# A change to a kernel

A Trainium2 kernel in Tile for eight cores. Each change is traced through the code before it is run; then its result is given, and at the end why.

## The inputs

From the reference program:

~~~python
kernel_name = 'mk_recurrent_d1_jaxref_r4_32292f'
~~~

The reference program's inputs, by name, type and shape, before any split over the cores:

~~~text
L0_attn_x: bfloat16 [1, 4096, 256]
L0_attn_ln_gamma: bfloat16 [256]
L0_attn_ln_beta: bfloat16 [256]
L0_attn_W_up: bfloat16 [256, 256]
L0_attn_b_up: bfloat16 [256]
L0_attn_conv_w: bfloat16 [128, 1, 3]
L0_attn_conv_b: bfloat16 [128]
L0_attn_W_delta: bfloat16 [128, 128]
L0_attn_b_delta: bfloat16 [128]
L0_attn_W_B: bfloat16 [128, 64]
L0_attn_W_C: bfloat16 [128, 64]
L0_attn_A_log: bfloat16 [128, 64]
L0_attn_D: bfloat16 [128]
L0_attn_W_down: bfloat16 [128, 256]
L0_attn_b_down: bfloat16 [256]
L0_ffn_gate: bfloat16 [256, 8]
L0_ffn_experts_w1: bfloat16 [8, 256, 1024]
L0_ffn_experts_w2: bfloat16 [8, 1024, 256]
L0_ffn_experts_w3: bfloat16 [8, 256, 1024]
~~~

## The kernel

This version passes the check below. Lines that stand in the diff are not repeated here, as marked.

~~~python
import numpy as np
import ml_dtypes
from contextlib import ExitStack
from concourse import mybir, bass
F = mybir.dt.float32
B = mybir.dt.bfloat16
U32 = mybir.dt.uint32
A = mybir.ActivationFunctionType
O = mybir.AluOpType
ET = mybir.EngineType
G = [list(range(8))]
CAP = 160
NE = 8
BF = ml_dtypes.bfloat16
EPS = 1e-5
def input_shard_spec():
    return {"L0_attn_A_log": (("core_a", "core_b", "hbm"), None)}
def _consts():
    ident = np.eye(128)
# ... lines 20 to 39 stand in the diff
    ).astype(np.float32)
    cf_d = nc.inline_tensor(fconst, name="cf32")
    mask_np = np.ones((8, 128), np.float32)
    mask_np[0] = 0
    mask_d = nc.inline_tensor(mask_np, name="hmask")
# ... lines 45 to 55 stand in the diff
        nc.vector.memset(xt[:, 1, :], 0.0)
        nc.vector.memset(xt[:, 5, :], 0.0)
        xr = x[0].rearrange("(p r q) h -> r q p h", p=4, r=8, q=128)
        xq = x[0].rearrange("(t q) h -> t q h", q=128)
        xh = x[0, 7 * 128:31 * 128].rearrange("(p r q) h -> r p q h", p=3, r=8, q=128)
        nc.sync.dma_start(out=xt[:, 0, :], in_=xr[bass.ds(pid, 1), :, 0, :].rearrange("o q h -> (o q) h"))
        nc.sync.dma_start(out=xt[0:2, 1, :], in_=xq[bass.ds((pid + 31) % 32, 1), 126:128, :].rearrange("o q h -> (o q) h"))
        nc.sync.dma_start(out=xt[:, 2:5, :], in_=xr[bass.ds(pid, 1), :, 1:4, :].rearrange("o q p h -> (o q) p h"))
        for p in range(3):
            nc.sync.dma_start(out=xt[2 * p:2 * p + 2, 5, :], in_=xh[bass.ds(pid, 1), p, 126:128, :].rearrange("o q h -> (o q) h"))
        hm = cp.tile([128, 1], F, name="hm")
        nc.sync.dma_start(out=hm[:], in_=mask_d[bass.ds(pid, 1), :].rearrange("o q -> q o"))
        wup = tp.tile([128, 2, 256], B, name="wup")
        nc.scalar.dma_start(out=wup[:], in_=ins["L0_attn_W_up"].rearrange("(k p) d -> p k d", p=128))
        gam = cp.tile([128, 2], B, name="gam")
        bet = cp.tile([128, 2], B, name="bet")
        bup = cp.tile([128, 2], B, name="bup")
        nc.scalar.dma_start(out=gam[:], in_=ins["L0_attn_ln_gamma"].rearrange("(k p) -> p k", p=128))
        nc.scalar.dma_start(out=bet[:], in_=ins["L0_attn_ln_beta"].rearrange("(k p) -> p k", p=128))
        nc.scalar.dma_start(out=bup[:], in_=ins["L0_attn_b_up"].rearrange("(k p) -> p k", p=128))
        cf = cp.tile([128, 138], F, name="cf")
        nc.gpsimd.dma_start(out=cf[:], in_=cf_d[:, :])
        identf = cf[:, 0:128]
        iota8 = cf[:, 128:136]
        slotid = cf[:, 136:138]
        vec = cp.tile([128, 6], B, name="vec")
        nc.scalar.dma_start(out=vec[:, 0:3], in_=ins["L0_attn_conv_w"].rearrange("d o k -> d (o k)"))
        for i, nm in enumerate(("L0_attn_conv_b", "L0_attn_b_delta", "L0_attn_D")):
            (nc.gpsimd if i else nc.scalar).dma_start(out=vec[:, 3 + i:4 + i], in_=ins[nm].rearrange("(p o) -> p o", o=1))
        wdl = cp.tile([128, 128], B, name="wdl")
        nc.gpsimd.dma_start(out=wdl[:], in_=ins["L0_attn_W_delta"][:, :])
        wb2 = cp.tile([128, 2, 64], B, name="wb2")
# ... lines 88 to 101 stand in the diff
        nc.sync.dma_start(out=alog[:], in_=ins["L0_attn_A_log"].rearrange("(j dd) n -> j (dd n)", dd=2))
        w1t, w3t, w2t = {}, {}, {}
        def load_w(e):
            w1t[e] = wp.tile([128, 2, 1024], B, name="w1", tag="w1")
            w3t[e] = wp.tile([128, 2, 1024], B, name="w3", tag="w3")
            w2t[e] = wp.tile([128, 8, 256], B, name="w2", tag="w2")
            nc.sync.dma_start(out=w1t[e][:], in_=ins["L0_ffn_experts_w1"][e].rearrange("(k p) i -> p k i", p=128))
            nc.sync.dma_start(out=w3t[e][:], in_=ins["L0_ffn_experts_w3"][e].rearrange("(k p) i -> p k i", p=128))
            nc.sync.dma_start(out=w2t[e][:], in_=ins["L0_ffn_experts_w2"][e].rearrange("(c p) h -> p c h", p=128))
        eps = cp.tile([128, 2], F, name="eps")
        nc.vector.memset(eps[:, 0:1], EPS)
        nc.vector.memset(eps[:, 1:2], EPS * EPS)
        for h in (wb2, wc2):
            nc.gpsimd.tensor_copy(out=h[:, 1, :], in_=h[:, 0, :])
        st6 = cp.tile([128, 6, 6], F, name="st6")
        mv = cp.tile([128, 6, 2], F, name="mv")
        lnw = cp.tile([128, 6], F, name="lnw")
        rs12 = cp.tile([128, 6], F, name="rs12")
        nb12 = cp.tile([128, 6], F, name="nb12")
        yn = tp.tile([128, 6, 256], F, name="yn")
        def ln(s0, s1):
            sl = slice(s0, s1)
# ... lines 124 to 135 stand in the diff
        wupg = cp.tile([128, 2, 256], B, name="wupg")
        for k in range(2):
            nc.vector.tensor_scalar(out=wupg[:, k, :], in0=wup[:, k, :], scalar1=gamf[:, k:k + 1], scalar2=None, op0=O.mult)
        pm = ps.tile([128, 2], F, name="pm", tag="M")
        for c in range(2):
            for k in range(2):
                nc.tensor.matmul(pm[:, c:c + 1], lhsT=wup[:, k, c * 128:(c + 1) * 128], rhs=bet[:, k:k + 1], start=k == 0, stop=k == 1)
        bias_up = cp.tile([128, 2], F, name="bias_up")
        nc.vector.tensor_tensor(out=bias_up[:], in0=pm[:], in1=bup[:], op=O.add)
        nc.vector.tensor_copy(out=vf[:], in_=vec[:])
        yn32 = tp.tile([128, 2, 4, 128], F, name="yn32")
        ub = cp.tile([128, 4, 128], B, name="ub")
# ... lines 148 to 154 stand in the diff
                for i, s in enumerate(slots):
                    nc.tensor.transpose(yT[k][:, i, 2:130], yn[:, s, k * 128:(k + 1) * 128], identf)
            ynb = cp.tile([128, 2, n, 130], B, name=f"ynb{g}")
# ... lines 158 to 163 stand in the diff
            lf = tp.tile([128, n, 130], F, name=f"lf{g}")
            nc.vector.tensor_scalar(out=lf[:], in0=lp[:], scalar1=bias_up[:, 0:1], scalar2=None, op0=O.add)
            if g == 0:
                nc.vector.tensor_scalar(out=lf[:, 0, 0:2], in0=lf[:, 0, 0:2], scalar1=hm[:], scalar2=None, op0=O.mult)
            c1 = tp.tile([128, n, 128], F, name=f"c1{g}")
            nc.vector.tensor_scalar(out=c1[:], in0=lf[:, :, 2:130], scalar1=vf[:, 2:3], scalar2=vf[:, 3:4], op0=O.mult, op1=O.add)
            nc.vector.scalar_tensor_tensor(out=c1[:], in0=lf[:, :, 1:129], scalar=vf[:, 1:2], in1=c1[:], op0=O.mult, op1=O.add)
            nc.vector.scalar_tensor_tensor(out=c1[:], in0=lf[:, :, 0:128], scalar=vf[:, 0:1], in1=c1[:], op0=O.mult, op1=O.add)
            eu = tp.tile([128, n, 128], F, name=f"eu{g}")
            nc.vector.tensor_scalar(out=eu[:], in0=c1[:], scalar1=-80.0, scalar2=None, op0=O.max)
            nc.scalar.activation(out=eu[:], in_=eu[:], func=A.Exp, scale=-1.0)
            nc.scalar.activation(out=eu[:], in_=eu[:], func=A.Ln, bias=1.0)
# ... lines 176 to 186 stand in the diff
            nc.scalar.activation(out=az[:], in_=az[:], func=A.Exp, scale=-1.0)
            nc.scalar.activation(out=az[:], in_=az[:], func=A.Ln, bias=1.0)
            dlf = tp.tile([128, n, 128], F, name=f"dlf{g}")
            nc.vector.tensor_scalar(out=dlf[:], in0=zd[:], scalar1=vf[:, 4:5], scalar2=0.0, op0=O.add, op1=O.max)
            b2l = tp.tile([128, n, 128], B, name=f"b2l{g}")
            nc.vector.tensor_copy(out=b2l[:], in_=bps[:])
            c2l = tp.tile([128, n, 128], B, name=f"c2l{g}")
            nc.scalar.activation(out=c2l[:], in_=cps[:], func=A.Copy)
            nc.vector.tensor_tensor(out=dlf[:], in0=dlf[:], in1=az[:], op=O.add)
            dul = tp.tile([128, n, 128], B, name=f"dul{g}")
            nc.vector.tensor_tensor(out=dul[:], in0=dlf[:], in1=u, op=O.mult)
# ... lines 198 to 236 stand in the diff
        rstd1 = cp.tile([128, 6], F, name="rstd1")
        std2 = cp.tile([128, 6], F, name="std2")
        nc.scalar.activation(out=lnv[:], in_=mv[:, :, 1], func=A.Ln, bias=eps[:, 0:1])
        nc.scalar.activation(out=rstd1[:], in_=lnv[:], func=A.Exp, scale=-0.5)
        nc.scalar.activation(out=std2[:], in_=lnw[:], func=A.Exp, scale=0.5)
        nc.vector.tensor_tensor(out=std2[:], in0=std2[:], in1=rstd1[:], op=O.mult)
        TS = [0, 2, 3, 4]
        lg = ps.tile([128, 4, 8], F, name="lg", tag="M")
        for p in range(4):
            for k in range(2):
                nc.tensor.matmul(lg[:, p, :], lhsT=yn32[:, k, p], rhs=gtf[:, k, :], start=k == 0, stop=k == 1)
        L = cp.tile([128, 4, 8], F, name="L")
        for p in range(4):
            nc.vector.tensor_scalar(out=L[:, p, :], in0=lg[:, p, :], scalar1=std2[:, TS[p]:TS[p] + 1], scalar2=None, op0=O.mult)
        m8 = cp.tile([128, 4, 8], F, name="m8")
        ix = cp.tile([128, 4, 8], U32, name="ix")
        for p in range(4):
            nc.vector.max(out=m8[:, p, :], in_=L[:, p, :])
            nc.vector.max_index(out=ix[:, p, :], in_max=m8[:, p, :], in_values=L[:, p, :])
        ixf = cp.tile([128, 4, 2], F, name="ixf")
        nc.vector.tensor_copy(out=ixf[:], in_=ix[:, :, 0:2])
        oh = [cp.tile([128, 4, 8], F, name=f"oh{i}") for i in range(2)]
        i8b = iota8.unsqueeze(1).broadcast_to((128, 4, 8))
        for i in range(2):
            nc.vector.tensor_tensor(out=oh[i][:], in0=i8b, in1=ixf[:, :, i:i + 1].broadcast_to((128, 4, 8)), op=O.is_equal)
        sel = cp.tile([128, 4, 8], B, name="sel")
        nc.vector.tensor_tensor(out=sel[:], in0=oh[0][:], in1=oh[1][:], op=O.add)
        dm = cp.tile([128, 4], F, name="dm")
        nc.vector.tensor_tensor(out=dm[:], in0=m8[:, :, 1], in1=m8[:, :, 0], op=O.subtract)
        w12 = cp.tile([128, 2, 4], F, name="w12")
        e2 = cp.tile([128, 4], F, name="e2")
        nc.scalar.activation(out=e2[:], in_=dm[:], func=A.Exp)
        nc.vector.tensor_scalar(out=w12[:, 0, :], in0=e2[:], scalar1=1.0, scalar2=None, op0=O.add)
        nc.vector.reciprocal(out=w12[:, 0, :], in_=w12[:, 0, :])
        nc.vector.tensor_tensor(out=w12[:, 1, :], in0=e2[:], in1=w12[:, 0, :], op=O.mult)
        for i in range(2):
            nc.vector.tensor_tensor(out=oh[i][:], in0=oh[i][:], in1=w12[:, i, :].unsqueeze(2).broadcast_to((128, 4, 8)), op=O.mult)
        tokw = cp.tile([128, 4, 8], F, name="tokw")
        nc.vector.tensor_tensor(out=tokw[:], in0=oh[0][:], in1=oh[1][:], op=O.add)
        pp = ps.tile([128, 4, 8], F, name="pp", tag="M")
        for p in range(4):
            for p2 in range(p + 1):
                nc.tensor.matmul(pp[:, p, :], lhsT=tri if p2 == p else ones, rhs=sel[:, p2, :], start=p2 == 0, stop=p2 == p)
        pos = cp.tile([128, 4, 8], F, name="pos")
        nc.vector.scalar_tensor_tensor(out=pos[:], in0=pp[:], scalar=1.0, in1=sel[:], op0=O.add, op1=O.mult)
        nc.vector.tensor_scalar(out=pos[:], in0=pos[:], scalar1=-1.0, scalar2=None, op0=O.add)
        posd = dp.tile([32, 128], B, name="posd")
        ptp = ps.tile([32, 128], F, name="ptp", tag="M")
# ... lines 285 to 293 stand in the diff
        for p in range(4):
            s = TS[p]
            nc.vector.tensor_scalar(out=xnb[:, p, :], in0=xt[:, s, :], scalar1=rstd1[:, s:s + 1], scalar2=nb1[:, s:s + 1], op0=O.mult, op1=O.add)
        tokwb = cp.tile([128, 4, 8], B, name="tokwb")
        nc.vector.tensor_copy(out=tokwb[:], in_=tokw[:])
        sr = cp.tile([128, 4, 128], B, name="sr")
        us = cp.tile([128, 4, 128], B, name="us")
        def right():
            rp = ps.tile([128, 4, 128], F, name="rp", tag="Gp", bufs=4)
            for g, (a, b) in enumerate(((0, 1), (1, 4))):
                for k in range(2):
                    nc.tensor.matmul(rp[:, a:b, :], lhsT=wupg[:, k, 128:256], rhs=yb[g][:, k, :, 2:130], start=k == 0, stop=k == 1)
            nc.scalar.activation(out=sr[:], in_=rp[:], func=A.Silu, bias=bias_up[:, 1:2])
# ... lines 307 to 314 stand in the diff
        def gather(e):
            P = sp.tile([128, 4, CAP], B, name="P", tag="P", bufs=2)
            for p in range(4):
                nc.vector.tensor_scalar(out=P[:, p, :], in0=iota, scalar1=pos[:, p, e:e + 1], scalar2=None, op0=O.is_equal)
            xgp = ps.tile([128, 2, CAP], F, name="xgp", tag="Gp", bufs=4)
            for hk in range(2):
                for p in range(4):
# ... lines 322 to 328 stand in the diff
                nc.tensor.matmul(wsp[:, 0:1], lhsT=P[:, p, 0:128], rhs=tokwb[:, p, e:e + 1], start=p == 0, stop=p == 3)
            for p in range(4):
                nc.tensor.matmul(wsp[:, 1:2], lhsT=P4[:, p].rearrange("p a b -> p (a b)"), rhs=tokwb[:, p, e:e + 1], start=p == 0, stop=p == 3)
            nc.vector.tensor_copy(out=wsf[:, e, :], in_=wsp[:])
            hid[e] = sp.tile([128, 8, CAP], B, name="hid", tag="hid", bufs=2)
        def unit(e, i):
            ics = UN[i]
            n = len(ics)
            gp = ps.tile([128, 3, CAP], F, name="gp", tag="Gp", bufs=4)
            up = ps.tile([128, 3, CAP], F, name="up", tag="Gp", bufs=4)
            for dst, w in ((gp, w1t[e]), (up, w3t[e])):
                for a, ic in enumerate(ics):
                    for k in range(2):
                        nc.tensor.matmul(dst[:, a, :], lhsT=w[:, k, ic * 128:(ic + 1) * 128], rhs=xg[e][:, k, :], start=k == 0, stop=k == 1)
            sg = sp.tile([128, 3, CAP], B, name="sg", tag="sg", bufs=2)
            nc.scalar.activation(out=sg[:, 0:n], in_=gp[:, 0:n], func=A.Silu)
            nc.vector.tensor_tensor(out=hid[e][:, ics[0]:ics[0] + n, :], in0=sg[:, 0:n], in1=up[:, 0:n], op=O.mult)
        def down(e):
            ep = ps.tile([128, 256], F, name="ep", tag="M")
            for ic in range(8):
                nc.tensor.matmul(ep[:], lhsT=hid[e][:, ic, 0:128], rhs=w2t[e][:, ic, :], start=ic == 0, stop=ic == 7)
            nc.scalar.activation(out=eo[:, e, 0, :], in_=ep[:], func=A.Copy, scale=wsf[:, e, 0:1])
            ep2 = ps.tile([128, 256], F, name="ep2", tag="M")
            for h in range(2):
                for c in range(4):
                    nc.tensor.matmul(ep2[32 * c:32 * c + 32, :], lhsT=hid[e][:, 4 * h + c, 128:160], rhs=w2t[e][:, 4 * h + c, :], start=h == 0, stop=h == 1, tile_position=(0, 32 * c))
# ... lines 355 to 362 stand in the diff
                for i in range(2):
                    p = 2 * p2 + i
                    for e in range(NE):
                        for b in range(2):
                            nc.tensor.matmul(fp[:, i, :], lhsT=PT[:, e, b, p, :], rhs=eo[:, e, b, :],
                                             start=(e == 0 and b == 0), stop=(e == NE - 1 and b == 1))
                nc.scalar.activation(out=gb[:, 2 * p2:2 * p2 + 2, :], in_=fp[:], func=A.Silu)
            bb = bdn[:].unsqueeze(1).broadcast_to((128, 4, 256))
            nc.gpsimd.tensor_tensor(out=base[:], in0=xnb[:], in1=bb, op=O.add)
# ... lines 372 to 424 stand in the diff
            nc.vector.tensor_tensor(out=gt[:], in0=gt[:], in1=us[:, p], op=O.add)
            op = ps.tile([128, 256], F, name="op", tag="M")
            nc.tensor.matmul(op[:], lhsT=gt[:], rhs=wdn[:], start=True, stop=True)
            of = sp.tile([128, 256], F, name="of", tag="of", bufs=2)
            nc.vector.tensor_tensor(out=of[:], in0=op[:], in1=gb[:, p, :], op=O.mult)
            ob = sp.tile([128, 256], B, name="ob", tag="ob", bufs=2)
            nc.vector.tensor_tensor(out=ob[:], in0=of[:], in1=base[:, p, :], op=O.add)
            ev = sp.tile([128, 8, 256], B, name="ev", tag="ev", bufs=2)
            with tc.collective(replica_groups=G, shared_outs=[ev[:]], sems=1) as cc:
# ... lines 434 to 470 stand in the diff
        for w in range(3):
            E(2)
            down(2 * w)
            load_w(2 * w + 3)
            E(1)
            R()
            down(2 * w + 1)
            if 2 * w + 4 < 8:
                load_w(2 * w + 4)
            E(1); R(); E(1); gather(2 * w + 2); R(); E(1); gather(2 * w + 3); R(); E(2); R()
            if w == 2:
                E(4)
# ... lines 483 to 489 stand in the diff
~~~

## The check

Each version is built for the chip and then run in the instruction-level simulator with its race detector on. The run must end, and the outputs must be finite and agree with the reference within bounds. A version can fail by a data race, a semaphore race, a deadlock, NaN or inf, wrong values, a read of memory that it has not written, or a refusal by the build. The simulator fills memory that was never written with NaN and refuses most reads of bytes that still belong to an earlier tile. Tile gives a tile its slot at its first write; tiles of one tag take their slots in the order in which the code first writes them, while other ready work may be reordered; a deadlock over slots is found when the kernel is built.

## Change 1, to the kernel above

~~~diff
--- before.py
+++ after.py
@@ -20,20 +20,21 @@
     tri = (np.arange(128)[:, None] < np.arange(128)[None, :]).astype(np.float64)
     ones = np.ones((128, 128))
     sely = np.zeros((128, 8, 16))
-    selb = np.zeros((128, 8, 128))
+    selb = np.zeros((64, 8, 128))
     for j in range(8):
         for dd in range(2):
             sely[dd * 64:(dd + 1) * 64, j, 2 * j + dd] = 1
-            for half in range(2):
-                selb[half * 16 + 2 * j + dd, j, dd * 64:(dd + 1) * 64] = 1
+            for q in range(4):
+                selb[q * 16 + 2 * j + dd, j, dd * 64:(dd + 1) * 64] = 1
     iota = np.broadcast_to(np.arange(CAP), (128, CAP))
-    return np.concatenate(
-        [ident, tri, ones, sely.reshape(128, -1), iota, selb.reshape(128, -1)], axis=1
-    ).astype(BF)
+    c = np.concatenate([ident, tri, ones, sely.reshape(128, -1), iota], axis=1)
+    return c.astype(BF), selb.reshape(64, -1).astype(BF)
 def kernel(tc, ins, outs):
     nc = tc.nc
     x = ins["L0_attn_x"]
-    cb_d = nc.inline_tensor(_consts(), name="cbf")
+    cb_np, selb_np = _consts()
+    cb_d = nc.inline_tensor(cb_np, name="cbf")
+    selb_d = nc.inline_tensor(selb_np, name="selbd")
     slot = np.stack([np.arange(128), 128 + np.arange(128) % 32], axis=1)
     fconst = np.concatenate(
         [np.eye(128), np.broadcast_to(np.arange(8), (128, 8)), slot], axis=1
@@ -45,11 +46,12 @@
     with ExitStack() as st:
         cp = st.enter_context(tc.sbuf_pool(name="cp", bufs=1))
         wp = st.enter_context(tc.sbuf_pool(name="wp", bufs=3))
+        xp = st.enter_context(tc.sbuf_pool(name="xp", bufs=1))
         fst = ExitStack()
         tp = fst.enter_context(tc.sbuf_pool(name="tp", bufs=1))
         ps = st.enter_context(tc.psum_pool(name="ps", bufs=1))
         dp = st.enter_context(tc.tile_pool(name="dr", bufs=1, space=bass.MemoryType.DRAM))
-        st.enter_context(tc.manual_schedule(engines={ET.Activation, ET.SP}))
+        st.enter_context(tc.manual_schedule(engines={ET.Activation, ET.SP, ET.Pool}))
         nc.scalar.preload_act_table_set("natural_log_exp_and_others")
         pid = nc.sync.partition_id()
         xt = cp.tile([128, 6, 256], B, name="xt")
@@ -88,14 +90,15 @@
         wc2 = cp.tile([128, 2, 64], B, name="wc2")
         nc.gpsimd.dma_start(out=wb2[:, 0, :], in_=ins["L0_attn_W_B"][:, :])
         nc.gpsimd.dma_start(out=wc2[:, 0, :], in_=ins["L0_attn_W_C"][:, :])
-        cb = cp.tile([128, 3 * 128 + 128 + CAP + 1024], B, name="cb")
+        selbt = cp.tile([64, 8, 128], B, name="selbt")
+        nc.sync.dma_start(out=selbt[:], in_=selb_d[:, :].rearrange("p (j c) -> p j c", j=8))
+        cb = cp.tile([128, 3 * 128 + 128 + CAP], B, name="cb")
         nc.sync.dma_start(out=cb[:], in_=cb_d[:, :])
         ident = cb[:, 0:128]
         tri = cb[:, 128:256]
         ones = cb[:, 256:384]
         sely = cb[:, 384:512].rearrange("p (j c) -> p j c", j=8)
         iota = cb[:, 512:512 + CAP]
-        selb = cb[0:32, 512 + CAP:].rearrange("p (j c) -> p j c", j=8)
         gtb = cp.tile([128, 2, 8], B, name="gtb")
         nc.sync.dma_start(out=gtb[:], in_=ins["L0_ffn_gate"].rearrange("(k p) e -> p k e", p=128))
         alog = tp.tile([8, 128], B, name="alog")
@@ -124,12 +127,15 @@
             for t in range(s0, s1):
                 nc.vector.bn_stats(out=st6[:, t, :], in_=xt[:, t, :])
                 nc.vector.bn_aggr(out=mv[:, t, :], in_=st6[:, t, :])
+        def ln2(s0, s1, eng):
+            sl = slice(s0, s1)
             nc.scalar.activation(out=lnw[:, sl], in_=mv[:, sl, 1], func=A.Ln, bias=eps[:, 1:2], scale=1.0 + EPS)
             nc.scalar.activation(out=rs12[:, sl], in_=lnw[:, sl], func=A.Exp, scale=-0.5)
             nc.vector.scalar_tensor_tensor(out=nb12[:, sl], in0=mv[:, sl, 0], scalar=-1.0, in1=rs12[:, sl], op0=O.mult, op1=O.mult)
             for t in range(s0, s1):
-                nc.vector.tensor_scalar(out=yn[:, t, :], in0=xt[:, t, :], scalar1=rs12[:, t:t + 1], scalar2=nb12[:, t:t + 1], op0=O.mult, op1=O.add)
+                eng.tensor_scalar(out=yn[:, t, :], in0=xt[:, t, :], scalar1=rs12[:, t:t + 1], scalar2=nb12[:, t:t + 1], op0=O.mult, op1=O.add)
         ln(0, 2)
+        ln2(0, 2, nc.vector)
         vf = cp.tile([128, 6], F, name="vf")
         gamf = cp.tile([128, 2], F, name="gamf")
         nc.vector.tensor_copy(out=gamf[:], in_=gam[:])
@@ -148,7 +154,8 @@
         yb, dlt, dud, dlt_c, dud_c = {}, [], [], {}, {}
         B2 = [cp.tile([128, 8, 128], B, name=f"B2_{p}") for p in range(4)]
         C2 = [cp.tile([128, 8, 128], B, name=f"C2_{p}") for p in range(4)]
-        def front(g, p0, n, slots, hs):
+        fr = {}
+        def front_up(g, p0, n, slots, hs):
             yT = [ps.tile([128, n, 130], F, name=f"yT{k}", tag="Gp", bufs=4) for k in range(2)]
             for k in range(2):
                 nc.tensor.transpose(yT[k][:, :, 0:2], yn[0:2 * n, hs, k * 128:(k + 1) * 128], identf[0:2 * n, 0:2 * n])
@@ -158,6 +165,9 @@
             yb[g] = ynb
             nc.vector.tensor_copy(out=ynb[:, 0], in_=yT[0][:])
             nc.scalar.activation(out=ynb[:, 1], in_=yT[1][:], func=A.Copy)
+            fr[g] = yT
+        def front_conv(g, p0, n):
+            ynb = yb[g]
             lp = ps.tile([128, n, 130], F, name="lp", tag="Gp", bufs=4)
             for k in range(2):
                 nc.tensor.matmul(lp[:], lhsT=wupg[:, k, 0:128], rhs=ynb[:, k], start=k == 0, stop=k == 1)
@@ -176,11 +186,13 @@
             nc.scalar.activation(out=eu[:], in_=eu[:], func=A.Exp, scale=-1.0)
             u = ub[:, p0:p0 + n, :]
             nc.vector.tensor_tensor(out=u, in0=c1[:], in1=eu[:], op=O.mult)
+        def front_delta(g, p0, n):
+            u = ub[:, p0:p0 + n, :]
             zd = ps.tile([128, n, 128], F, name="zd", tag="Gp", bufs=4)
             nc.tensor.matmul(zd[:], lhsT=wdl[:], rhs=u, start=True, stop=True)
-            bps = ps.tile([128, n, 128], F, name="bps", tag="dl", bufs=2)
+            bps = ps.tile([128, n, 128], F, name="bps", tag="M2", bufs=1)
             nc.tensor.matmul(bps[:], lhsT=wb2[:].rearrange("p a b -> p (a b)"), rhs=u, start=True, stop=True)
-            cps = ps.tile([128, n, 128], F, name="cps", tag="dl", bufs=2)
+            cps = ps.tile([128, n, 128], F, name="cps", tag="M", bufs=1)
             nc.tensor.matmul(cps[:], lhsT=wc2[:].rearrange("p a b -> p (a b)"), rhs=u, start=True, stop=True)
             az = tp.tile([128, n, 128], F, name=f"az{g}")
             nc.scalar.activation(out=az[:], in_=zd[:], func=A.Abs, bias=vf[:, 4:5])
@@ -198,39 +210,138 @@
             hl = tp.tile([128, 2, n, 128], B, name=f"hl{g}")
             nc.vector.tensor_copy(out=hl[:, 0], in_=dlf[:])
             nc.vector.tensor_tensor(out=hl[:, 1], in0=dlf[:], in1=hl[:, 0], op=O.subtract)
-            dl_t = cp.tile([32, n, 8, 128], B, name=f"dlt{g}")
-            du_t = dp.tile([16, n, 8, 128], B, name=f"dud{g}")
+            fr[g, 1] = (b2l, c2l, dul, hl)
+        exd = {}
+        for g, (p0, n) in enumerate(((0, 1), (1, 3))):
+            exd[g] = (cp.tile([64, n, 8, 128], B, name=f"dlt{g}"), dp.tile([16, n, 8, 128], B, name=f"dud{g}"))
             for i in range(n):
-                dlt_c[p0 + i] = (dl_t, i)
-                dud_c[p0 + i] = (du_t, i)
-            ps_ = list(range(p0, p0 + n))
-            outs_ = [dl_t[:], du_t[:]] + [B2[p][:] for p in ps_] + [C2[p][:] for p in ps_]
+                dlt_c[p0 + i] = (exd[g][0], i)
+                dud_c[p0 + i] = (exd[g][1], i)
+        def ex_outs(g, p0, n):
+            return [exd[g][0][:], exd[g][1][:]] + [B2[p][:] for p in range(p0, p0 + n)] + [C2[p][:] for p in range(p0, p0 + n)]
+        def ex_send(cc, g, p0, n):
+            dl_t, du_t = exd[g]
+            b2l, c2l, dul, hl = fr[g, 1]
             pat = "R (S a) q c -> S a q R c"
-            with tc.collective(replica_groups=G, shared_outs=outs_, sems=2 + 2 * n) as cc:
-                S = cc.sems
-                i0 = cc.remote_dma_broadcast_einops(du_t[:], dul[:], remote_sem=S[0], rearrange=pat)
-                i1 = cc.remote_dma_broadcast_einops(dl_t[0:16], hl[:, 0], remote_sem=S[1], rearrange=pat)
-                i1 += cc.remote_dma_broadcast_einops(dl_t[16:32], hl[:, 1], remote_sem=S[1], rearrange=pat)
-                ib, ic = [], []
-                for i, p in enumerate(ps_):
-                    ib.append(cc.remote_dma_broadcast_einops(B2[p][:], b2l[:, i], remote_sem=S[2 + 2 * i], repeat="R p c -> S p R c"))
-                    ic.append(cc.remote_dma_broadcast_einops(C2[p][:], c2l[:, i], remote_sem=S[3 + 2 * i], repeat="R p c -> S p R c"))
-                cc.wait_inc(S[0], i0, acquire=[du_t[:]])
-                cc.wait_inc(S[1], i1, acquire=[dl_t[:]])
-                for i, p in enumerate(ps_):
-                    cc.wait_inc(S[2 + 2 * i], ib[i], acquire=[B2[p][:]])
-                    cc.wait_inc(S[3 + 2 * i], ic[i], acquire=[C2[p][:]])
-            for i, s in enumerate(slots):
-                for k in range(2):
-                    nc.scalar.activation(out=yn32[:, k, p0 + i], in_=yT[k][:, i, 2:130], func=A.Copy)
-        front(0, 0, 1, [0], 1)
+            S = cc.sems
+            i0 = cc.remote_dma_broadcast_einops(du_t[:], dul[:], remote_sem=S[0], rearrange=pat)
+            i1 = 0
+            for q in range(4):
+                i1 += cc.remote_dma_broadcast_einops(dl_t[16 * q:16 * q + 16], hl[:, q % 2], remote_sem=S[1], rearrange=pat)
+            ib, ic = [], []
+            for i in range(n):
+                ib.append(cc.remote_dma_broadcast_einops(B2[p0 + i][:], b2l[:, i], remote_sem=S[2 + 2 * i], repeat="R p c -> S p R c"))
+                ic.append(cc.remote_dma_broadcast_einops(C2[p0 + i][:], c2l[:, i], remote_sem=S[3 + 2 * i], repeat="R p c -> S p R c"))
+            cc.wait_inc(S[0], i0, acquire=[du_t[:]])
+            cc.wait_inc(S[1], i1, acquire=[dl_t[:]])
+            for i in range(n):
+                cc.wait_inc(S[2 + 2 * i], ib[i], acquire=[B2[p0 + i][:]])
+                cc.wait_inc(S[3 + 2 * i], ic[i], acquire=[C2[p0 + i][:]])
+        with tc.collective(replica_groups=G, shared_outs=ex_outs(0, 0, 1), sems=4) as cc:
+            front_up(0, 0, 1, [0], 1)
+            front_conv(0, 0, 1)
+            ln(2, 6)
+            ln2(2, 6, nc.gpsimd)
+            front_delta(0, 0, 1)
+            ex_send(cc, 0, 0, 1)
         pa = ps.tile([128, 8], B, name="pa", tag="M")
         nc.tensor.transpose(pa[:, 0:8], alog[:], ident[0:8, 0:8])
         aneg = cp.tile([128, 8], F, name="aneg")
         nc.scalar.activation(out=aneg[:], in_=pa[:], func=A.Exp)
         nc.vector.tensor_scalar(out=aneg[:], in0=aneg[:], scalar1=-1.0, scalar2=None, op0=O.mult)
-        ln(2, 6)
-        front(1, 1, 3, [2, 3, 4], 5)
+        last = cp.tile([128, 8], F, name="last")
+        dub, dAs, ypsd, bs = {}, {}, {}, {}
+        def load_du(p, q):
+            du_t, i = dud_c[p]
+            t = xp.tile([128, 2, 1024], B, name="dub", tag="dub", bufs=4)
+            dub[p, q] = t
+            for dd in range(2):
+                src = du_t[:].rearrange("(j dd) q r c -> dd q j (r c)", dd=2)[dd:dd + 1, i, 2 * q:2 * q + 2, :]
+                nc.sync.dma_start(out=t[64 * dd:64 * dd + 64], in_=src.broadcast_to((64, 2, 1024)))
+        def ex(s):
+            p, j = divmod(s, 8)
+            dl_t, i = dlt_c[p]
+            dA = xp.tile([128, 1024], F, name="dA", tag="dA", bufs=7)
+            dAs[s] = dA
+            dls = [ps.tile([128, 512], F, name=f"dl{hh}", tag="dl" if hh == 0 else "M2") for hh in range(2)]
+            for hh in range(2):
+                nc.tensor.matmul(dls[hh][:], lhsT=selbt[32 * hh:32 * hh + 32, j, :], rhs=dl_t[32 * hh:32 * hh + 32, i, 4 * hh:4 * hh + 4, :],
+                                 start=True, stop=True, tile_position=(32 * hh, 0))
+            for hh in range(2):
+                nc.scalar.activation(out=dA[:, hh * 512:(hh + 1) * 512], in_=dls[hh][:], func=A.Exp, scale=aneg[:, j:j + 1])
+        def bstep(s):
+            p, j = divmod(s, 8)
+            b = xp.tile([128, 1024], B, name="b", tag="b", bufs=4)
+            bs[s] = b
+            nc.gpsimd.tensor_tensor(out=b[:], in0=B2[p][:].rearrange("p a b -> p (a b)"), in1=dub[p, j // 2][:, j % 2, :], op=O.mult)
+        def scan(s):
+            p, j = divmod(s, 8)
+            if j == 0:
+                ypsd[p] = ps.tile([128, 512], F, name="yps", tag="Y", bufs=1)
+            yps = ypsd[p]
+            h = xp.tile([128, 1024], B, name="h", tag="h", bufs=3)
+            nc.vector.tensor_tensor_scan(out=h[:], data0=dAs[s][:], data1=bs[s][:], initial=0.0 if p == 0 else last[:, j:j + 1], op0=O.mult, op1=O.add)
+            if p < 3:
+                nc.vector.tensor_copy(out=last[:, j:j + 1], in_=h[:, 1023:1024])
+            ch = xp.tile([128, 1024], B, name="ch", tag="ch", bufs=3)
+            eng = nc.gpsimd if s % 3 == 1 and s < 29 else nc.vector
+            eng.tensor_tensor(out=ch[:], in0=C2[p][:].rearrange("p a b -> p (a b)"), in1=h[:], op=O.mult)
+            for hh in range(2):
+                nc.tensor.matmul(yps[32 * hh:32 * hh + 16, :], lhsT=sely[:, j, :], rhs=ch[:, hh * 512:(hh + 1) * 512],
+                                 start=j == 0, stop=j == 7, tile_position=(0, 32 * hh))
+            if j == 7:
+                y = xp.tile([16, 8, 128], B, name="ysb", tag="ysb", bufs=1)
+                for hh in range(2):
+                    nc.vector.tensor_copy(out=y[:, 4 * hh:4 * hh + 4, :], in_=yps[32 * hh:32 * hh + 16, :].rearrange("p (a b) -> p a b", a=4))
+                ysb[p] = y
+        nex, nb, nsc, nl = [0], [0], [0], [0]
+        ysb, yT_in = {}, {}
+        def LD(k=1):
+            for _ in range(k):
+                if nl[0] < 16:
+                    load_du(nl[0] // 4, nl[0] % 4)
+                    nl[0] += 1
+        def E(k=1):
+            for _ in range(k):
+                if nex[0] < 32:
+                    ex(nex[0])
+                    nex[0] += 1
+        def bpre(k):
+            while nb[0] < min(32, k):
+                bstep(nb[0])
+                nb[0] += 1
+        def R():
+            s = nsc[0]
+            if s < 32:
+                bpre(s + 3)
+                scan(s)
+                nsc[0] += 1
+                if s % 8 == 1 and s > 8:
+                    send_y(s // 8 - 1)
+                if s % 2 == 1:
+                    LD()
+        def send_y(p):
+            yr = cp.tile([128, 128], B, name=f"yr{p}")
+            with tc.collective(replica_groups=G, shared_outs=[yr[:]], sems=1) as cc:
+                i = cc.remote_dma_broadcast_einops(yr[:], ysb[p][:], remote_sem=cc.sems[0], rearrange="R a S c -> S (R a) c")
+                cc.wait_inc(cc.sems[0], i, acquire=[yr[:]])
+            yT_in[p] = yr
+        load_w(0)
+        LD(4)
+        with tc.collective(replica_groups=G, shared_outs=ex_outs(1, 1, 3), sems=8) as cc:
+            front_up(1, 1, 3, [2, 3, 4], 5)
+            front_conv(1, 1, 3)
+            E(1)
+            bpre(2)
+            front_delta(1, 1, 3)
+            E(1)
+            bpre(3)
+            ex_send(cc, 1, 1, 3)
+        for g, (p0, slots) in enumerate(((0, [0]), (1, [2, 3, 4]))):
+            for i, s in enumerate(slots):
+                for k in range(2):
+                    nc.scalar.activation(out=yn32[:, k, p0 + i], in_=fr[g][k][:, i, 2:130], func=A.Copy)
+        R()
         gtf = cp.tile([128, 2, 8], F, name="gtf")
         nc.vector.tensor_copy(out=gtf[:], in_=gtb[:])
         lnv = cp.tile([128, 6], F, name="lnv")
@@ -285,9 +396,7 @@
         nc.tensor.transpose(ptp[:], pos[:].rearrange("p a b -> p (a b)"), identf)
         ptb = cp.tile([32, 128], B, name="ptb")
         nc.vector.tensor_copy(out=ptb[:], in_=ptp[:])
-        nc.gpsimd.dma_start(out=posd[:], in_=ptb[:])
-        posB = cp.tile([128, 4, 8, 128], B, name="posB")
-        nc.gpsimd.dma_start(out=posB[:], in_=posd[:].rearrange("(o p e) c -> o p e c", o=1, p=4).broadcast_to((128, 4, 8, 128)))
+        nc.scalar.dma_start(out=posd[:], in_=ptb[:])
         nb1 = cp.tile([128, 6], F, name="nb1")
         nc.vector.scalar_tensor_tensor(out=nb1[:], in0=mv[:, :, 0], scalar=-1.0, in1=rstd1[:], op0=O.mult, op1=O.mult)
         xnb = cp.tile([128, 4, 256], B, name="xnb")
@@ -307,8 +416,8 @@
             nc.vector.scalar_tensor_tensor(out=us[:], in0=ub[:], scalar=vf[:, 5:6], in1=sr[:], op0=O.mult, op1=O.mult)
         fst.close()
         sp = st.enter_context(tc.sbuf_pool(name="sp", bufs=1, reuse_waits="tile"))
-        PT = cp.tile([128, NE, 2, 4, 128], B, name="PT")
-        eo = cp.tile([128, NE, 2, 256], B, name="eo")
+        PT = sp.tile([128, NE, 2, 4, 128], B, name="PT")
+        eo = sp.tile([128, NE, 2, 256], B, name="eo")
         wsf = cp.tile([128, NE, 2], F, name="wsf")
         xg, hid = {}, {}
         UN = [(0, 1, 2), (3, 4, 5), (6, 7)]
@@ -322,7 +431,7 @@
                     nc.tensor.matmul(xgp[:, hk, :], lhsT=xnb[:, p, hk * 128:(hk + 1) * 128], rhs=P[:, p, :], start=p == 0, stop=p == 3)
             xg[e] = sp.tile([128, 2, CAP], B, name="xg", tag="xg", bufs=2)
             nc.scalar.activation(out=xg[e][:], in_=xgp[:], func=A.Copy)
-            P4 = sp.tile([128, 4, 4, 32], B, name="P4", tag="P4", bufs=2)
+            P4 = sp.tile([128, 4, 4, 32], B, name="P4", tag="P4", bufs=1)
             nc.gpsimd.tensor_copy(out=P4[:], in_=P[:, :, 128:160].unsqueeze(2).broadcast_to((128, 4, 4, 32)))
             wsp = ps.tile([128, 2], F, name="wsp", tag="M")
             for p in range(4):
@@ -355,8 +464,8 @@
             nc.scalar.activation(out=eo[:, e, 1, :], in_=ep2[:], func=A.Copy, scale=wsf[:, e, 1:2])
             for b in range(2):
                 nc.vector.tensor_scalar(out=PT[:, e, b], in0=posB[:, :, e, :], scalar1=slotid[:, b:b + 1], scalar2=None, op0=O.is_equal)
-        gb = cp.tile([128, 4, 256], B, name="gb")
-        base = cp.tile([128, 4, 256], F, name="base")
+        gb = sp.tile([128, 4, 256], B, name="gb")
+        base = sp.tile([128, 4, 256], F, name="base")
         def combine():
             for p2 in range(2):
                 fp = ps.tile([128, 2, 256], F, name="fp", tag="Gp", bufs=4)
@@ -372,53 +481,6 @@
             nc.gpsimd.tensor_tensor(out=base[:], in0=base[:], in1=gb[:], op=O.mult)
             nc.gpsimd.tensor_tensor(out=base[:, 0:1], in0=base[:, 0:1], in1=xt[:, 0:1, :], op=O.add)
             nc.gpsimd.tensor_tensor(out=base[:, 1:4], in0=base[:, 1:4], in1=xt[:, 2:5, :], op=O.add)
-        last = cp.tile([128, 8], F, name="last")
-        dub, dAs, ypsd = {}, {}, {}
-        def load_du(p, q):
-            du_t, i = dud_c[p]
-            t = sp.tile([128, 2, 1024], B, name="dub", tag="dub", bufs=4)
-            dub[p, q] = t
-            for dd in range(2):
-                src = du_t[:].rearrange("(j dd) q r c -> dd q j (r c)", dd=2)[dd:dd + 1, i, 2 * q:2 * q + 2, :]
-                nc.sync.dma_start(out=t[64 * dd:64 * dd + 64], in_=src.broadcast_to((64, 2, 1024)))
-        def ex(s):
-            p, j = divmod(s, 8)
-            dl_t, i = dlt_c[p]
-            dA = sp.tile([128, 1024], F, name="dA", tag="dA", bufs=7)
-            dAs[s] = dA
-            for hh in range(2):
-                dl = ps.tile([128, 512], F, name="dl", tag="dl", bufs=2)
-                nc.tensor.matmul(dl[:], lhsT=selb[:, j, :], rhs=dl_t[:, i, 4 * hh:4 * hh + 4, :].rearrange("p a b -> p (a b)"), start=True, stop=True)
-                nc.scalar.activation(out=dA[:, hh * 512:(hh + 1) * 512], in_=dl[:], func=A.Exp, scale=aneg[:, j:j + 1])
-        def rest(s):
-            p, j = divmod(s, 8)
-            if j == 0:
-                ypsd[p] = ps.tile([128, 512], F, name="yps", tag="Y", bufs=1)
-            yps = ypsd[p]
-            b = sp.tile([128, 1024], B, name="b", tag="b", bufs=3)
-            nc.gpsimd.tensor_tensor(out=b[:], in0=B2[p][:].rearrange("p a b -> p (a b)"), in1=dub[p, j // 2][:, j % 2, :], op=O.mult)
-            h = sp.tile([128, 1024], B, name="h", tag="h", bufs=3)
-            nc.vector.tensor_tensor_scan(out=h[:], data0=dAs[s][:], data1=b[:], initial=0.0 if p == 0 else last[:, j:j + 1], op0=O.mult, op1=O.add)
-            if p < 3:
-                nc.gpsimd.tensor_copy(out=last[:, j:j + 1], in_=h[:, 1023:1024])
-            ch = sp.tile([128, 1024], B, name="ch", tag="ch", bufs=3)
-            eng = nc.gpsimd if s % 3 == 1 and s < 29 else nc.vector
-            eng.tensor_tensor(out=ch[:], in0=C2[p][:].rearrange("p a b -> p (a b)"), in1=h[:], op=O.mult)
-            for hh in range(2):
-                nc.tensor.matmul(yps[32 * hh:32 * hh + 16, :], lhsT=sely[:, j, :], rhs=ch[:, hh * 512:(hh + 1) * 512],
-                                 start=j == 0, stop=j == 7, tile_position=(0, 32 * hh))
-            if j == 7:
-                send_y(p, yps)
-        yT_in = {}
-        def send_y(p, yps):
-            y = sp.tile([16, 8, 128], B, name="ysb", tag="ysb", bufs=1)
-            for hh in range(2):
-                nc.vector.tensor_copy(out=y[:, 4 * hh:4 * hh + 4, :], in_=yps[32 * hh:32 * hh + 16, :].rearrange("p (a b) -> p a b", a=4))
-            yr = cp.tile([128, 128], B, name=f"yr{p}")
-            with tc.collective(replica_groups=G, shared_outs=[yr[:]], sems=1) as cc:
-                i = cc.remote_dma_broadcast_einops(yr[:], y[:], remote_sem=cc.sems[0], rearrange="R a S c -> S (R a) c")
-                cc.wait_inc(cc.sems[0], i, acquire=[yr[:]])
-            yT_in[p] = yr
         def final(p):
             gt = sp.tile([128, 128], B, name="gt", tag="gt", bufs=2)
             nc.vector.tensor_tensor(out=gt[:], in0=yT_in[p][:], in1=sr[:, p], op=O.mult)
@@ -434,37 +496,21 @@
                 i = cc.remote_dma_broadcast_einops(ev[:], ob[:], remote_sem=cc.sems[0], repeat="R p c -> S p R c")
                 cc.wait_inc(cc.sems[0], i, acquire=[ev[:]])
             nc.sync.dma_start(out=outs[0][0].rearrange("(p r q) h -> p q r h", p=4, r=8)[p], in_=ev[:])
-        load_w(0)
-        for q in range(4):
-            load_du(0, q)
         load_w(1)
+        posB = sp.tile([128, 4, 8, 128], B, name="posB")
+        nc.sync.dma_start(out=posB[:], in_=posd[:].rearrange("(o p e) c -> o p e c", o=1, p=4).broadcast_to((128, 4, 8, 128)))
         load_w(2)
         wdn = cp.tile([128, 256], B, name="wdn")
         nc.sync.dma_start(out=wdn[:], in_=ins["L0_attn_W_down"][:, :])
         bdn = cp.tile([128, 256], B, name="bdn")
         nc.sync.dma_start(out=bdn[:], in_=ins["L0_attn_b_down"].rearrange("(o h) -> o h", o=1).broadcast_to((128, 256)))
-        nex, nrest, nl = [0], [0], [4]
-        def E(k=1):
-            for _ in range(k):
-                if nex[0] < 32:
-                    ex(nex[0])
-                    nex[0] += 1
-        def R():
-            if nrest[0] < 32:
-                s = nrest[0]
-                rest(s)
-                nrest[0] += 1
-                if s % 2 == 1 and nl[0] < 16:
-                    load_du(nl[0] // 4, nl[0] % 4)
-                    nl[0] += 1
         def window(e0, first=False):
             if first:
                 right()
             R(); unit(e0, 0); unit(e0, 1)
             R(); unit(e0, 2); unit(e0 + 1, 0)
             R(); unit(e0 + 1, 1); unit(e0 + 1, 2)
-        E(6)
-        R()
+        E(4)
         gather(0)
         gather(1)
         window(0, True)
@@ -483,7 +529,8 @@
             window(2 * w + 2)
         down(6); R(); down(7); R()
         combine()
-        while nrest[0] < 32:
+        while nsc[0] < 32:
             R()
+        send_y(3)
         for p in range(4):
             final(p)
~~~

### Trace

1. Hunks in order.
- `_consts`: `selb` shrinks to 64 rows, four 16-row copies, and becomes its own inline tensor `selbd`.
- Pools: new `xp`, opened before `tp`. `manual_schedule` gains `ET.Pool`.
- `selbt` [64, 8, 128] gets its own DMA; `cb` loses 1024 columns.
- `ln` is split into `ln` (statistics) and `ln2(s0, s1, eng)`.
- `front` becomes `front_up`, `front_conv`, `front_delta`; `fr[g] = yT` carries the PSUM tiles out. `bps` moves to tag `M2`, `cps` to tag `M`.
- `exd`, `ex_outs`, `ex_send`: `dl_t` has 64 partitions. The first collective encloses the group 0 front and `ln(2, 6)`; the second encloses the group 1 front with `E(1)`, `bpre` and `E(1)` between its parts.
- The `yn32` copies leave `front` and stand after the second collective, for both groups.
- `rest` splits into `bstep` and `scan`; `ex` uses two row tiles with tags `dl` and `M2`; `send_y` is delayed.
- `posd` store moves to the Activation queue, `posB` load to SP. `PT`, `eo`, `gb`, `base` move to `sp`; `P4` has one buffer.
- The tail: `E(6)` becomes `E(4)`, and `send_y(3)` is added.

2. `selbt` rows. For q in 0..3, row 16q + 2j + dd of column block j is 1 on columns dd*64 to dd*64+63. `ex` uses rows 32hh to 32hh+31, so each half sums two rows: 2j+dd and 16+2j+dd. `ex_send` fills `dl_t[16*q:16*q+16]` from `hl[:, q % 2]`, so rows 0-15 are high parts, 16-31 low, 32-47 high, 48-63 low. For j = 7, dd = 1, hh = 1: rows 47 and 63, high plus low of channel 15. The sum is the same as before.

3. PSUM budget. `Gp` 4, `dl` 1 (the pool default), `M` 1, `M2` 1, `Y` 1: eight banks, the whole of PSUM. The largest tile is `yT` or `lp` with n = 3: 3*130*4 = 1560 bytes, inside 2048. The two row tiles of `ex` write `dls[0]` in `dl` and `dls[1]` in `M2`, separate banks, which is what the Trainium skill's PSUM page asks for different row tiles. No fault here.

4. Does the new timing of the `yn32` copies keep `Gp` slots alive for too long? First writes of tag `Gp`, in code order, from the printed lines:
- group 0, `front_up`: `yT0`, `yT1`, slots 0 and 1;
- group 0, `front_conv`: `lp`, slot 2;
- group 0, `front_delta`: `zd`, slot 3;
- group 1, `front_up`: `yT0`, `yT1`;
- group 1, `front_conv`: `lp`;
- group 1, `front_delta`: `zd`.

5. Readers of each group 0 tile. `lp` is read by `nc.vector.tensor_scalar(out=lf[:], in0=lp[:], ...)`; slot 2 then frees. `zd` is read by the `Abs` activation and by `in0=zd[:]` of `dlf`; slot 3 then frees. `yT[0]` and `yT[1]` are read by the two `ynb` copies, and, because of `fr[g] = yT`, also by
`nc.scalar.activation(out=yn32[:, k, p0 + i], in_=fr[g][k][:, i, 2:130], func=A.Copy)`.
A tile is released only after all its accessors, so slots 0 and 1 stay taken until those copies run.

6. Group 1, `front_up`: `yT0` and `yT1` take slots 2 and 3 once group 0's `lp` and `zd` are done. They too have `yn32` copies as last readers. All four `Gp` slots are now held, every one waiting for a `yn32` copy.

7. Group 1, `front_conv`: `lp = ps.tile([128, n, 130], F, name="lp", tag="Gp", bufs=4)` is first written by the `wupg` matmul, and needs a fifth slot. What could free one? Only group 0's `yn32` copies; group 1's copies come after them in the same loop.

8. Can those copies run first? They depend only on `yT` of group 0, so as data they are ready. They are on `nc.scalar`, and the code has `tc.manual_schedule(engines={ET.Activation, ET.SP, ET.Pool})`, so Activation work is taken to keep the order in which the code writes it; Activation was already in that set. Before the copies stand, on Activation, the group 1 `eu` activations of `front_conv(1, 1, 3)`:
`nc.scalar.activation(out=eu[:], in_=eu[:], func=A.Exp, scale=-1.0)`.
Its `eu` comes from `c1`, `c1` from `lf`, and `lf` from `lp`.

9. The cycle, closed: the `lp` matmul of group 1 waits for a `Gp` slot; the slot waits for the group 0 `yn32` copy; that copy stands behind the group 1 `Exp` on Activation; the `Exp` waits, through `c1` and `lf`, for `lp`. Reordering on TensorE or VectorE does not help, since `lp` has no other bank and each link is a data edge, a slot edge or the Activation order.

10. Was the same cycle present before? There the `yn32` copies ended each `front`, so group 0's `yT` pair was released ahead of any group 1 Activation work. Within one `front` the tag needs exactly `yT0`, `yT1`, `lp`, `zd`: four slots. The move of the copies makes the demand five at `lp`, six at `zd`.

11. Could the group 0 pair escape the loop? `for g, (p0, slots) in enumerate(((0, [0]), (1, [2, 3, 4])))` starts with g = 0 and reads `fr[0][k][:, 0, 2:130]` for both k. So both slots are really held, not dropped. `fr[g, 1]` is a different key and overwrites nothing.

12. Other places, briefly. `bps` in `M2` follows `dls[1]` of the first `E(1)`, whose reader is the Activation `Exp` written just before: no cycle. `cps` in `M` follows `pa`, read by the `aneg` activation, written earlier. GpSimd's new `tensor_scalar` in `ln2(2, 6, nc.gpsimd)` reads `xt`, `rs12`, `nb12` and writes `yn`, all SBUF, so the ban on PSUM is kept.

13. Pool order: `R` for s calls `bpre(s + 3)` before `scan(s)`, so at most `b` tiles s, s+1 and s+2 are live, against four slots. `dub`: `LD(4)` loads 16/4 = quarters 0-3, and s = 1 adds quarter 4, ahead of `b` 8 at s = 6. `send_y` runs at s = 9, 17, 25 and finally for p = 3; `ysb[0]` is written at s = 7, before its send. `posB` is assigned before the first `down` call. These hold.

14. Space: `PT`, `eo`, `gb` and `base` move from `cp` to `sp`, which opens after `fst.close()`, while the `xp` tiles now live beside `tp`. The total is not formed here, so a refusal for space stays a small possibility.

15. Weighing. The one definite fault is the slot cycle over `Gp`: four `yT` tiles hold all four slots while `lp` of group 1 must be written before Activation can reach the copies that release them. It holds on every schedule that keeps Activation in code order, and a deadlock over slots is found when the kernel is built. The forecast is a deadlock, ahead of any run.

Verdict before the run: it deadlocks (chance of passing: 5 in 100).

### Result

The version deadlocked.

~~~text
concourse.bass_interp.DeadlockException: Deadlock detected!
Tile lp_319 (needed by I-320, InstMatmult from kernel.py::173) is waiting for a slot of tag 'Gp' of pool 'ps' (bufs=4); all of that tag's slots are held by yT0_207, yT0_306, yT1_208, yT1_307.
Tile dl0_368 (needed by I-370, InstMatmult from kernel.py::268) is waiting for a slot of tag 'dl' of pool 'ps' (bufs=1); all of that tag's slots are held by dl0_335.
If the tiles on a line above must be live at the same time, raise bufs= for their tag or give some of them another tag.
Core 0, ins I-321, InstMatmult from kernel.py::173 deadlocked waiting for instruction I-320, InstMatmult from kernel.py::173 to start in instruction I-321
Core 0, ins I-323, InstTensorScalarPtr from kernel.py::175 deadlocked waiting for instruction I-321, InstMatmult from kernel.py::173 to complete in instruction I-323
Core 0, ins I-325, InstTensorScalarPtr from kernel.py::179 deadlocked waiting for instruction I-323, InstTensorScalarPtr from kernel.py::175 to complete in instruction I-325
Core 0, ins I-326, InstTensorScalarPtr from kernel.py::180 deadlocked waiting for instruction I-323, InstTensorScalarPtr from kernel.py::175 to complete in instruction I-326
Core 0, ins I-326, InstTensorScalarPtr from kernel.py::180 deadlocked waiting for instruction I-325, InstTensorScalarPtr from kernel.py::179 to complete in instruction I-326
Core 0, ins I-327, InstTensorScalarPtr from kernel.py::181 deadlocked waiting for instruction I-326, InstTensorScalarPtr from kernel.py::180 to complete in instruction I-327
Core 0, ins I-327, InstTensorScalarPtr from kernel.py::181 deadlocked waiting for instruction I-323, InstTensorScalarPtr from kernel.py::175 to complete in instruction I-327
Core 0, ins I-329, InstTensorScalarPtr from kernel.py::183 deadlocked waiting for instruction I-327, InstTensorScalarPtr from kernel.py::181 to complete in instruction I-329
[cut]
~~~

## Trying a fix

Step 9 found this cycle: lp_319 needs a fifth Gp slot while yT0_207, yT1_208 and group 1's yT0_306, yT1_307 hold all four. dl0_368 waits for dl0_335, whose Exp stands behind the blocked group 1 activations. Group 0's copies must precede them on Activation.

~~~diff
--- before.py
+++ after.py
@@ -245,4 +245,6 @@
             front_delta(0, 0, 1)
             ex_send(cc, 0, 0, 1)
+        for k in range(2):
+            nc.scalar.activation(out=yn32[:, k, 0], in_=fr[0][k][:, 0, 2:130], func=A.Copy)
         pa = ps.tile([128, 8], B, name="pa", tag="M")
         nc.tensor.transpose(pa[:, 0:8], alog[:], ident[0:8, 0:8])
@@ -338,8 +340,7 @@
             bpre(3)
             ex_send(cc, 1, 1, 3)
-        for g, (p0, slots) in enumerate(((0, [0]), (1, [2, 3, 4]))):
-            for i, s in enumerate(slots):
-                for k in range(2):
-                    nc.scalar.activation(out=yn32[:, k, p0 + i], in_=fr[g][k][:, i, 2:130], func=A.Copy)
+        for i in range(3):
+            for k in range(2):
+                nc.scalar.activation(out=yn32[:, k, 1 + i], in_=fr[1][k][:, i, 2:130], func=A.Copy)
         R()
         gtf = cp.tile([128, 2, 8], F, name="gtf")
~~~

Group 0's yT pair is released before group 1's Activation work. Group 1 then needs its yT pair, lp and zd: four Gp slots. Its first E(1) can run its Exp, which frees dl0_335 for the second. No tile is added, and all eight yn32 slices are still written once. The remaining risk is a fault that the build deadlock hid, in the overlapped collectives, or the sp space, which is not totalled here. Chance of passing: 77 in 100.

The patched version passed the check.

The run confirms that releasing group 0's `yT` pair ahead of group 1's Activation work cures the fault, and it clears the forecast's risks of a hidden fault and of `sp` space; nothing was run on a chip. Given up: group 0's copies no longer wait until after the second collective. "must precede them on Activation" is too strong: copies on VectorE, outside `manual_schedule`, would not stand behind that work either, though no run tried this. "four `Gp` slots" counts tiles: group 1's `zd` needs `u`, hence `lf`, so `lp` is already read, and only three of its `Gp` tiles are live at once.

## Why change 1 failed

The deciding rule is that a tile keeps its slot until its last reader, with Activation kept in code order by `manual_schedule`. The first half is the slot rule that the trace applies in step 5; the second is inferred from the `manual_schedule` line, and the runs fit it. Before the change, each `front` ended with its own `yn32` copies, so group 0's pair was released before any group 1 Activation work.

On a chip. The build stops while the instructions are being ordered, so no program exists and nothing reaches a chip.

The trace in hindsight. Steps 4 to 9 decided the case, and they hold. Some side counts are false. Step 3 says "The largest tile is `yT` or `lp`" at 1560 bytes, but `dls`, `yps` and `rp` are 512 fp32, 2048 bytes, exactly one bank.

Step 10 says "five at `lp`, six at `zd`": `zd` needs `u`, hence `lf`, so `lp` is already read, and live demand at `zd` is five. For the same reason one `front` has three `Gp` tiles live at once, so "exactly" four is wrong.

Step 8's Activation order was an inference from `manual_schedule`; the results fit it. Step 14 left the space open; the patched version, with the same pools and tiles, settles it.

To carry over. When a helper is split and a read of its PSUM tiles is moved past a second call of it, count the slots both calls hold, and check whether the releasing read stands, on an engine kept in code order, behind work that needs another slot of that tag.
